# A change to a kernel

A Trainium2 kernel in raw Bass. Each change is traced through the code before it is run; then its result is given, and at the end why.

## The inputs

From the reference program:

~~~python
kernel_name = 'mk_gnn_preln_d2_gnn_r8_f19c20'
~~~

The reference program's inputs, by name, type and shape:

~~~text
x: float32 [6250, 128]
src: int32 [206250]
dst: int32 [206250]
edge_attr_64: float32 [206250, 64]
L0_gnn_W1: float32 [128, 128]
L0_gnn_b1: float32 [128]
L0_gnn_W2: float32 [128, 128]
L0_gnn_b2: float32 [128]
L1_gnn_u: float32 [64, 64]
L1_gnn_w1: float32 [256, 256]
L1_gnn_b1: float32 [256]
L1_gnn_w2: float32 [256, 256]
L1_gnn_b2: float32 [256]
L1_gnn_w3: float32 [256, 128]
L1_gnn_b3: float32 [128]
~~~

## The kernel

This version passes the check below. Parts that the changes do not touch are left out, as marked.

~~~python
import itertools
from contextlib import ExitStack
import concourse.bass as bass
from concourse import mybir
ALU = mybir.AluOpType
ACT = mybir.ActivationFunctionType
AX = mybir.AxisListType
F32 = mybir.dt.float32
F16 = mybir.dt.float16
I32 = mybir.dt.int32
I16 = mybir.dt.int16
P = 128
N, F = 6250, 128
# ... lines 14 to 26 left out
GN = GW * WN
NG = NW // GW
BG = 7
NB = NG // BG
BN = BG * GN
HG = HI // BG
BP = BN // PN
# ... lines 34 to 73 left out
def build(nc, x, src, dst, attr, W1, b1, W2, b2, u, w1, c1, w2, c2, w3, c3, out):
    with ExitStack() as top:
        def sb(name, shape, dt, ctx=top):
            return ctx.enter_context(nc.sbuf_tensor(name, shape, dt))
        def ps(name, shape, ctx):
            return ctx.enter_context(nc.psum_tensor(name, shape, F32))
        def sem(name, ctx=top):
            return ctx.enter_context(nc.semaphore(name))
# ... lines 82 to 127 left out
        def inverse_root(ch, y, root, d, t):
            ch.link(nc.vector.reciprocal(y, root))
            ch.link(nc.vector.tensor_tensor(t, y, y, ALU.mult))
            ch.link(nc.vector.tensor_tensor(t, t, d, ALU.mult))
            ch.link(nc.vector.tensor_scalar(t, t, -0.5, 1.5, ALU.mult, ALU.add))
            ch.link(nc.vector.tensor_tensor(y, y, t, ALU.mult))
# ... lines 134 to 171 left out
        def setup(ph):
# ... lines 173 to 293 left out
            def setup_sync(sp):
# ... lines 295 to 326 left out
                for n in range(UNITS_A):
                    load_unit(None, n // AU, n % AU)
                    if n == AU - 1:
# ... lines 330 to 334 left out
                        with nc.allow_non_contiguous_dma(reason="a bias, one element per partition"):
# ... lines 336 to 351 left out
            def setup_gpsimd(pool):
# ... lines 353 to 391 left out
                nc.gpsimd.tensor_scalar(sdis[:, :], dis[:, :], SC1, 0.0, ALU.mult, ALU.add).then_inc(s_sdis, 1)
# ... lines 393 to 415 left out
            def setup_vector(dve):
# ... lines 417 to 463 left out
                for n in range(UNITS_A):
# ... lines 465 to 488 left out
                    elif m == 19:
                        dve.wait_ge(s_root, 1)
                        inverse_root(ch, rstd[:, :], root[:, :], var[:, :], tmp[:, :])
                        nc.vector.scalar_tensor_tensor(out=shift[:, :], in0=mean_var[:, :, 0], scalar=-1.0,
                                                       in1=rstd[:, :], op0=ALU.mult, op1=ALU.mult).then_inc(s_shift, 1)
# ... lines 494 to 501 left out
                    elif m == 8:
                        dve.wait_ge(s_w, 32)
                        nc.vector.tensor_tensor(square[:, :], W1_sb[:, :], W1_sb[:, :], ALU.mult).then_inc(s_square, 1)
# ... lines 505 to 513 left out
                    elif m == 11:
                        for n, c in EDGES:
                            ch.step(nc.vector.tensor_copy(ql[0:n, c, 1], src_i[0:n, c]))
                            nc.vector.scalar_tensor_tensor(out=ql[0:n, c, 0], in0=dst_i[0:n, c], scalar=float(HI),
                                                           in1=hi_i[0:n, c], op0=ALU.mult, op1=ALU.add
                                                           ).then_inc(s_codes, 1)
                        ch.wait()
                    elif m == 20:
                        dve.wait_ge(s_recounted, HI)
                        ch.link(nc.vector.tensor_scalar(cnt2[:, :], sign2[:, :], 0.5, SR / 2.0, ALU.mult, ALU.add))
                        nc.vector.scalar_tensor_tensor(out=cnt[:, 0:HI], in0=cnt[:, 0:HI], scalar=float(SR),
                                                       in1=cnt2[:, :], op0=ALU.mult, op1=ALU.add).then_inc(s_first, 1)
# ... lines 526 to 559 left out
                    elif m == 21:
                        dve.wait_ge(s_norm, 1)
                        ch_b = Chain(dve, s_bound)
                        ch_b.link(nc.vector.tensor_scalar(bound[:, :], b1_sb[:, :], -1.0, None, ALU.mult))
                        ch_b.link(nc.vector.tensor_tensor(bound[:, :], bound[:, :], b1_sb[:, :], ALU.max))
                        ch_b.link(nc.vector.scalar_tensor_tensor(out=bound[:, :], in0=norm[:, :], scalar=float(F) ** 0.5,
                                                                 in1=bound[:, :], op0=ALU.mult, op1=ALU.add))
                    elif m == 30:
                        dve.wait_ge(s_bound, 4)
                        ch_b.n = 4
                        ch_b.link(nc.vector.tensor_scalar(inv2[:, :], bound[:, :], 1.0 / TOP, 1e-30, ALU.mult, ALU.max))
# ... lines 571 to 594 left out
            def setup_scalar(act):
                def count_rows(b):
                    for k in range(b * SB, (b + 1) * SB):
                        if k >= CR:
                            act.wait_ge(s_counted, k - CR + 1)
                        nc.scalar.activation(cmp[:, k % CR, :], heads_b[:, :], ACT.Sign, bias=tgt[:, k:k + 1], scale=-1.0,
# ... lines 601 to 603 left out
                    nc.scalar.activation(row_i[:, ks], sign[:, ks], ACT.Relu, bias=half[:, :], scale=0.5
                                         ).then_inc(s_rows_i, 1)
                    nc.scalar.activation(cnt[:, ks], sign[:, ks], ACT.Relu, bias=half[:, :], scale=0.5
                                         ).then_inc(s_row_f, 1)
                def recount_rows(b):
                    act.wait_ge(s_rows[b], 16 * SB)
                    for k in range(b * SB, (b + 1) * SB):
                        if k >= CR:
                            act.wait_ge(s_recounted, k - CR + 1)
                        nc.scalar.activation(again[:, k % CR, :], rows[:, k % (RB * SB), :], ACT.Sign,
                                             bias=tgt[:, k:k + 1], scale=-1.0, accum_out=sign2[:, k:k + 1]
# ... lines 615 to 636 left out
                for i, (k, n) in enumerate(BATCH):
                    for c in range(k, k + n):
                        ins = nc.scalar.activation(h[:, c, :], h[:, c, :], ACT.Relu, bias=shift[:, c:c + 1],
# ... lines 640 to 659 left out
                def scale(q):
# ... lines 661 to 663 left out
                    for c in range(n):
                        ins = nc.scalar.activation(scaled[:, q % 2, c, :], h[:, k + c, :], ACT.Identity,
# ... lines 666 to 727 left out
                    elif m == 21:
                        pe.wait_ge(s_first, 1)
                        nc.tensor.matmul(next_p[:, :], below[:, :], cnt[:, 0:HI], start=True, stop=False)
                        nc.tensor.matmul(next_p[:, :], corner[:, :], cnt[:, 1:HI + 1], start=False, stop=True
                                         ).then_inc(s_small_p, 2)
                        nc.tensor.transpose(firstT_p[:, :], cnt[:, 0:HI], ident[:, :]).then_inc(s_small_p, 1)
                    elif m == 23:
                        pe.wait_ge(s_next, 1)
                        nc.tensor.transpose(nextT_p[:, :], next_sb[:, :], ident[:, :]).then_inc(s_small_p, 1)
                    elif m == 25:
                        pe.wait_ge(s_dis, 1)
                        pe.wait_ge(s_mxT, 1)
                        nc.tensor.transpose(disT_p[:, :], dis[:, :], ident[:, :]).then_inc(s_small_p, 1)
                        nc.tensor.transpose(mx_p[:, :], mxT[:, :], ident[0:HI, 0:HI]).then_inc(s_small_p, 1)
                    elif m == 28:
                        pe.wait_ge(s_startT, 16)
                        pe.wait_ge(s_disT, 1)
                        nc.tensor.transpose(start_p[:, :], startT[:, 0:TP * PN:PN], ident[0:FETCHES, 0:FETCHES]
                                            ).then_inc(s_small_p, 1)
                def further():
                    rounds = attr_rounds(pe)
                    with pe.If(rounds > 1):
                        with pe.Fori(1, rounds) as r:
                            with pe.Fori(0, TURNS) as i:
                                for k in range(AU):
                                    sum_unit(r, i, k)
                return further
            return (setup_sync, setup_gpsimd, setup_vector, setup_scalar, setup_tensor), s_moved, s_summed
        with ExitStack() as ph:
            (setup_sync, setup_gpsimd, setup_vector, setup_scalar, setup_tensor), s_moved, s_summed = setup(ph)
        MOVED = UNITS_A * AQ + AS * AQ
        GP, GN4 = BN // 4, 4
        TURN = [NB - 2, NB - 1] + list(range(NB - 2))
        DONE = [BN * b // P for b in range(NB + 1)]
        UNITS = BG * GU
        WINDOWS = BG * GW
        M1, M2 = w1.shape[1] // P, w2.shape[1] // P
        assert M1 == M2 and DONE[NB] == HI
        KU = F + EF
        SLOPE = 0.01
        AFTER = (5, 9, 26, 29, 36, 43, 46)
        adj_all = sb("adj_all", [P, 2 * HI * BN + 2 * GU * UP * MV], F16)
        adj = adj_all[:, 0:2 * HI * BN].rearrange("p (b h n) -> p b h n", b=2, h=HI)
        mv = adj_all[:, 2 * HI * BN:2 * HI * BN + 2 * GU * UP * MV].rearrange(
            "p (b u w n) -> p b u w n", b=2, u=GU, w=UP)
        total = sb("total", [P, NP], F32)
        g2 = total[:, :].bitcast(F16).rearrange("p (c s f) -> p c s f", s=2, f=F)
        total2 = g_all[:, :, :, :].rearrange("p c s f -> p (c s f)").bitcast(F32)
        h0 = ql_1[:, :, :, :, :].rearrange("p h k s t -> p h (k s t)").rearrange("p h (c f) -> p h c f", f=F)
        uv = sb("uv", [P, 2, 4, F], F32)
        with ExitStack() as first:
            code = sb("code", [P, 2, 2, BP, 2], F16, first)
            st = sb("st", [P, 2, GU, UP, P], F16, first)
        z1 = sb("z1", [P, M1, BN], F32)
        a1 = sb("a1", [P, M1, BN], F32)
        z2 = sb("z2", [P, M2, BN], F32)
        a2 = sb("a2", [P, M2, BN], F32)
        hT = sb("hT2", [P, BN], F32)
        yT = sb("yT", [P, BN], F32)
        hl = sb("hl", [P, GN4, F], F32)
        xt = sb("xt", [P, 2, GN4, F], F32)
        late = adj_all[:, 2 * HI * BN:2 * HI * BN + 2 * GU * UP * MV].bitcast(F32)
        used = itertools.accumulate((2 * BN, F, M1 * P, M1 * P, M1 * P, M1 * M2 * P, M2 * F, F, GP, NB * 4), initial=0)
        cuts = list(used)
        assert cuts[-1] <= GU * UP * MV
        tot, W_sb, w1a, w1b, w1u, w2_sb, w3_sb, b2_row, dis_g, scale_out = (
            late[:, a:b] for a, b in zip(cuts, cuts[1:]))
        tot = tot.rearrange("p (h n) -> p h n", h=2)
        w1b, w1u, dis_g = w1b[0:EF, :], w1u[0:EF, :], dis_g[0:NB * 4, :]
        w2_sb = w2_sb.rearrange("p (m n) -> p m n", m=M1)
        w3_sb = w3_sb.rearrange("p (m n) -> p m n", m=M2)
        b1_row = sb("b1_row", [P, F], F32)
        u_sb = sb("u_sb", [EF, 1], F32)
        c1_sb = sb("c1_sb", [P, M1], F32)
        c2_sb = sb("c2_sb", [P, M2], F32)
        c3_sb = sb("c3_sb", [P, 1], F32)
        ident16 = sb("ident16", [P, P], F16)
        scale_own = sb("scale_own", [P, HI], F32)
        scale_next = sb("scale_next", [P, HI], F32)
        stats = sb("stats", [P, GN4, 6], F32)
        mean_var = sb("mean_var", [P, GN4, 2], F32)
        var, root, rstd, tmp, shift = (sb(f"{n}_l", [P, GN4], F32) for n in ("var", "root", "rstd", "tmp", "shift"))
        with ExitStack() as ph:
            loops_set = sem("loops_set", ph)
            win_p = ps("win_p", [P, 4, 512], ph)
            code_p = ps("code_p", [P, 2, 2, TP], ph)
            dense_p = ps("dense_p", [P, 2, 512], ph)
            lin_p = ps("lin_p", [P, 4, F], ph)
            zz_p = win_p[:, 0:2, 0:BN]
            turn_p = win_p[:, 2, 0:BN]
            yT_p = win_p[:, 3, 0:BN]
            y_p = win_p[0:GP, 0, 0:GN4 * F].rearrange("p (k f) -> p k f", f=F)
            s_w = sem("s_w2", ph)
            s_vec = sem("s_vec", ph)
            s_ident = sem("s_ident", ph)
            s_row = sem("s_row", ph)
            s_small = sem("s_small", ph)
            s_c1 = sem("s_c1", ph)
            s_pad = sem("s_pad2", ph)
            turned = sem("turned", ph)
            codes_ready = sem("codes_ready", ph)
            hot_ready = sem("hot_ready", ph)
            built = sem("built", ph)
            evicted = sem("evicted", ph)
            saved = [sem(f"saved{h}", ph) for h in range(2)]
            dense_done = sem("dense_done", ph)
            taken = sem("taken", ph)
            lin1_done = sem("lin1_done", ph)
            u_ready = sem("u_ready", ph)
            v_ready = sem("v_ready", ph)
            hi_ready = sem("hi_ready", ph)
            lo_ready = sem("lo_ready", ph)
            adj_ready = [sem(f"adj_ready{h}", ph) for h in range(2)]
            small_ready = [sem(f"small_ready{h}", ph) for h in range(2)]
            stored = [sem(f"stored{h}", ph) for h in range(2)]
            xh_ready = sem("xh_ready", ph)
            h_halved = sem("h_halved", ph)
            dense2_done = sem("dense2_done", ph)
            tot_ready = sem("tot_ready", ph)
            lin_done = sem("lin_done", ph)
            t_ready = sem("t_ready", ph)
            var_ready = sem("var_ready", ph)
            root_ready = sem("root_ready", ph)
            shift_ready = sem("shift_ready", ph)
            hl_ready = sem("hl_ready", ph)
            turn_done = sem("turn_done", ph)
            hT_ready = sem("hT_ready", ph)
            z1p_done = sem("z1p_done", ph)
            z1_ready = sem("z1_ready", ph)
            a1_ready = sem("a1_ready", ph)
            z2p_done = sem("z2p_done", ph)
            z2_ready = sem("z2_ready", ph)
            a2_ready = sem("a2_ready", ph)
            yT_done = sem("yT_done", ph)
            yT_ready = sem("yT_ready", ph)
            y_done = sem("y_done", ph)
            y_added = sem("y_added", ph)
            s_chain = sem("s_chain", ph)
            s_stage = sem("s_stage", ph)
            s_opened = sem("s_opened", ph)
            own_done = sem("own_done", ph)
            own_kept = sem("own_kept", ph)
            CHAIN = 16 + 3 * GN4
            W_LOADS = 10
            VECTORS = 3
            def next_stage(eng, n):
                eng.drain()
                eng.sem_inc(s_stage, 1)
                eng.wait_ge(s_stage, 5 * n)
            def open_general(eng):
                eng.drain()
                eng.sem_inc(s_opened, 1)
                eng.wait_ge(s_opened, 5)
            class Rounds:
                def __init__(self, layer):
                    self.layer = layer
                    self.turned = sem(f"turned_r{layer}", ph)
                    self.codes_ready = sem(f"codes_ready_r{layer}", ph)
                    self.hot_ready = sem(f"hot_ready_r{layer}", ph)
                    self.built = sem(f"built_r{layer}", ph)
                    self.evicted = sem(f"evicted_r{layer}", ph)
                    self.dense_done = sem(f"dense_done_r{layer}", ph)
                    self.taken = sem(f"taken_r{layer}", ph)
                    self.s_start = sem(f"s_start_r{layer}", ph)
                    self.indices = sem(f"indices_r{layer}", ph)
                    self.relative = sem(f"relative_r{layer}", ph)
                    self.fetched = [sem(f"fetched_r{layer}_{h}", ph) for h in range(2)]
                def gpsimd(self, pool, rounds):
                    def fetch(r, i, h):
                        gate(pool, self.turned, r * NB + i * 2 + (h + 1))
                        fetch_codes(pool, start_1, start_i1, ql_1, self.indices, self.fetched, r, i, h)
                    def subtract(r, i, h):
                        subtract_codes(pool, ql_1, self.fetched, self.relative, r, i, h)
                    def next_round(r):
                        nc.gpsimd.tensor_scalar(start_1[:, :], start_1[:, :], float(P), float(E), ALU.add, ALU.min
                                                ).then_inc(self.s_start, 1)
                        gate(pool, self.s_start, r + 2)
                    nc.gpsimd.tensor_copy(start_1[:, :], pstart[:, :]).then_inc(self.s_start, 1)
                    gate(pool, self.s_start, 1)
                    with pool.Fori(0, rounds) as r:
                        fetch(r, 0, 0)
                        with pool.Fori(0, NB // 2 - 1) as i:
                            fetch(r, i, 1)
                            subtract(r, i, 0)
# ... lines 912 to 917 left out
                def vector(self, dve, rounds, sums):
# ... lines 919 to 933 left out
                    def add_block(r, b):
                        dve.wait_ge(self.dense_done, r * NB + b + 2)
                        nc.vector.tensor_tensor(
                            sums[:, bass.ds(b * BN, BN)], sums[:, bass.ds(b * BN, BN)],
                            dense_p[:, bass.ds(b % 2, 1), 0:BN].rearrange("p b n -> p (b n)"), ALU.add
# ... lines 939 to 952 left out
                def scalar(self, act, rounds):
# ... lines 954 to 960 left out
                    def evict_block(r, b):
                        with act.Fori(0, BG) as j:
                            for k in range(GW):
                                gate(act, self.built, r * NW + b * (BG * GW) + j * GW + (2 * GW + k + 1))
                                nc.scalar.copy(
                                    adj[:, bass.ds(b % 2, 1), :, bass.ds(j * GN + k * WN, WN)]
# ... lines 967 to 978 left out
                def tensor(self, pe, rounds, g):
# ... lines 980 to 1001 left out
                    def multiply(half, j, k):
                        c = j * HG + k
                        for s in range(2):
                            ins = nc.tensor.matmul(dense_p[:, half, 0:BN], g[:, c, s, :], adj[:, half, c, :],
# ... lines 1006 to 1062 left out
            def _(sp):
                further = setup_sync(sp)
                def load_weights():
# ... lines 1066 to 1072 left out
                    with nc.allow_non_contiguous_dma(reason="vectors, one element per partition"):
                        sp.dma_start(u_sb[:, :], u[0:1, :].rearrange("a n -> n a")).then_inc(s_w, 16)
                        sp.dma_start(c1_sb[:, :], c1.rearrange("(m p) -> p m", p=P)).then_inc(s_w, 16)
# ... lines 1076 to 1078 left out
                        sp.dma_start(c2_sb[:, :], c2.rearrange("(m p) -> p m", p=P)).then_inc(s_vec, 16)
                def load_x(e):
                    b, h = TURN[e], e % 2
                    n = (min((b + 1) * BN, N) - b * BN) // GP
                    sp.dma_start(xt[0:GP, h, 0:n, :],
                                 x[b * BN:b * BN + n * GP, :].rearrange("(k p) f -> p k f", p=GP)
                                 ).then_inc(small_ready[h], 16)
                    if n < GN4:
                        sp.wait_ge(s_pad, 1)
                        sp.dma_start(xt[0:N - b * BN - n * GP, h, n, :], x[b * BN + n * GP:N, :]
                                     ).then_inc(small_ready[h], 16)
                def load_h(e):
                    b, h = TURN[e], e % 2
                    sp.dma_start(h0[:, h, :, :], h_d[b * BN:(b + 1) * BN, :].rearrange("(k p) f -> p k f", p=GP)
# ... lines 1093 to 1101 left out
                with sp.If(held["sp"] < 2):
                    load_x(0)
                    load_x(1)
                    for b in range(NB - 2):
                        sp.wait_ge(evicted, (b + 1) * WINDOWS)
                        sp.dma_start(adj_d[:, :, b * BN:(b + 1) * BN], adj[:, b % 2, :, :]).then_inc(saved[b % 2], 16)
# ... lines 1108 to 1112 left out
                    for e in range(2, NB):
                        sp.wait_ge(dense2_done, e - 1)
                        sp.wait_ge(saved[TURN[e] % 2], 16 * (TURN[e] // 2 + 1))
                        sp.dma_start(adj[:, e % 2, :, :], adj_d[:, :, TURN[e] * BN:(TURN[e] + 1) * BN]
# ... lines 1117 to 1128 left out
            def _(pool):
                setup_gpsimd(pool)
                def add_half(e):
                    h = e % 2
                    pool.wait_ge(small_ready[h], 32 * (e // 2 + 1) + (16 if h else 0))
                    nc.gpsimd.tensor_scalar(out=h0[:, h, :, :], in0=h0[:, h, :, :], scalar1=0.5, scalar2=0.0,
                                            op0=ALU.mult, op1=ALU.add).then_inc(h_halved, 1)
# ... lines 1136 to 1138 left out
                def store(e):
                    b, h = TURN[e], e % 2
                    n = (min((b + 1) * BN, N) - b * BN) // GP
                    pool.wait_ge(y_added, e + 1)
                    pool.dma_start(out[b * BN:b * BN + n * GP, :].rearrange("(k p) f -> p k f", p=GP),
                                   xt[0:GP, h, 0:n, :]).then_inc(stored[h], 16)
                    if n < GN4:
                        pool.dma_start(out[b * BN + n * GP:N, :], xt[0:N - b * BN - n * GP, h, n, :]
# ... lines 1147 to 1190 left out
            def _(dve):
                further = setup_vector(dve)
                def vectors():
                    nc.vector.tensor_scalar(scale_own[:, :], dis[:, :], inv[:, 0:1], None, ALU.mult).then_inc(s_ident, 1)
                    nc.vector.tensor_scalar(scale_next[:, :], dis[:, :], scale2[:, 0:1], None, ALU.mult
                                            ).then_inc(s_ident, 1)
                def small_vectors():
                    dve.wait_ge(s_small, 1)
                    dve.wait_ge(s_w, 16 * W_LOADS)
                    nc.vector.tensor_tensor(c1_sb[:, :], c1_sb[:, :], lin_p[:, 0, 0:M1], ALU.add).then_inc(s_c1, 1)
                    nc.vector.tensor_scalar(scale_out[0:GP, :], lin_p[0:GP, 1, 0:NB * 4], inv2[0:GP, 0:1], 0.5,
                                            ALU.mult, ALU.mult).then_inc(s_c1, 1)
                    nc.vector.tensor_scalar(b2_row[:, :], b2_row[:, :], 0.5, None, ALU.mult).then_inc(s_c1, 1)
                def add_bias(t):
# ... lines 1205 to 1208 left out
                    if t >= 2:
                        dve.wait_ge(lo_ready, t - 1)
                    for k in range(DONE[t + 1] - c):
                        ins = nc.vector.scalar_tensor_tensor(
                            out=uv[:, t % 2, k, :], in0=lin_p[:, k, :], scalar=scale_own[:, c + k:c + k + 1],
                            in1=b1_row[:, :], op0=ALU.mult, op1=ALU.add)
                    ins.then_inc(u_ready, 1)
                def low(t):
                    c, n = DONE[t], DONE[t + 1] - DONE[t]
                    dve.wait_ge(hi_ready, t + 1)
                    nc.vector.tensor_tensor(g2[:, c:c + n, 1, :], uv[:, t % 2, 0:n, :], g2[:, c:c + n, 0, :],
                                            ALU.subtract).then_inc(lo_ready, 1)
                def finish(e):
                    b, h = TURN[e], e % 2
                    step = [0]
                    def link(ins):
                        step[0] += 1
                        ins.then_inc(s_chain, 1)
                        dve.wait_ge(s_chain, e * CHAIN + step[0])
                    dve.wait_ge(lin_done, e + 1)
                    dve.wait_ge(s_c1, 3)
                    if e >= 1:
                        dve.wait_ge(turn_done, e)
                    for k in range(GN4):
                        ins = nc.vector.scalar_tensor_tensor(
                            out=hl[0:GP, k, :], in0=lin_p[0:GP, k, :], scalar=scale_out[0:GP, b * 4 + k:b * 4 + k + 1],
                            in1=b2_row[0:GP, :], op0=ALU.mult, op1=ALU.add).then_inc(t_ready, 1)
                    dve.wait_ge(t_ready, (e + 1) * GN4)
                    dve.wait_ge(xh_ready, e + 1)
                    link(nc.vector.scalar_tensor_tensor(out=xt[0:GP, h, :, :], in0=hl[0:GP, :, :], scalar=0.0,
                                                        in1=xt[0:GP, h, :, :], op0=ALU.max, op1=ALU.add))
                    for k in range(GN4):
                        step[0] += 1
                        nc.vector.bn_stats(stats[0:GP, k, :], xt[0:GP, h, k, :]).then_inc(s_chain, 1)
                    dve.wait_ge(s_chain, e * CHAIN + step[0])
                    for k in range(GN4):
                        step[0] += 1
                        nc.vector.bn_aggr(mean_var[0:GP, k, :], stats[0:GP, k, :]).then_inc(s_chain, 1)
                    dve.wait_ge(s_chain, e * CHAIN + step[0])
                    nc.vector.tensor_scalar(var[0:GP, :], mean_var[0:GP, :, 1], EPS, None, ALU.add
                                            ).then_inc(var_ready, 1)
                    dve.wait_ge(root_ready, e + 1)
                    link(nc.vector.reciprocal(rstd[0:GP, :], root[0:GP, :]))
                    link(nc.vector.tensor_tensor(tmp[0:GP, :], rstd[0:GP, :], rstd[0:GP, :], ALU.mult))
                    link(nc.vector.tensor_tensor(tmp[0:GP, :], tmp[0:GP, :], var[0:GP, :], ALU.mult))
                    link(nc.vector.tensor_scalar(tmp[0:GP, :], tmp[0:GP, :], -0.5, 1.5, ALU.mult, ALU.add))
                    link(nc.vector.tensor_tensor(rstd[0:GP, :], rstd[0:GP, :], tmp[0:GP, :], ALU.mult))
                    nc.vector.scalar_tensor_tensor(out=shift[0:GP, :], in0=mean_var[0:GP, :, 0], scalar=-1.0,
                                                   in1=rstd[0:GP, :], op0=ALU.mult, op1=ALU.mult
                                                   ).then_inc(shift_ready, 1)
                    dve.wait_ge(turn_done, e + 1)
                    nc.vector.tensor_copy(hT[:, :], turn_p[:, :]).then_inc(hT_ready, 1)
                    for z, a, z_ready, a_ready in ((z1, a1, z1_ready, a1_ready), (z2, a2, z2_ready, a2_ready)):
                        for q in range(M1):
                            dve.wait_ge(z_ready, e * M1 + (q + 1))
                            nc.vector.scalar_tensor_tensor(out=a[:, q, :], in0=z[:, q, :], scalar=SLOPE,
                                                           in1=z[:, q, :], op0=ALU.mult, op1=ALU.max
                                                           ).then_inc(a_ready, 1)
                    assert step[0] <= CHAIN
                    dve.sem_inc(s_chain, CHAIN - step[0])
                    dve.wait_ge(y_done, e + 1)
                    nc.vector.tensor_tensor(xt[0:GP, h, :, :], xt[0:GP, h, :, :], y_p[:, :, :], ALU.add
                                            ).then_inc(y_added, 1)
                nc.vector.memset(xt[:, 1, GN4 - 1, :], 0.0).then_inc(s_pad, 1)
                nc.vector.tensor_copy(ident16[:, :], ident[:, :]).then_inc(s_ident, 1)
                with dve.If(held["dve"] < 2):
                    for b in range(NB):
                        for j in range(BG):
                            if b == 1 and j == 1:
                                vectors()
                            if b >= 2 and j == 4:
                                add_bias(b - 2)
                            if b >= 3 and j == 1:
                                low(b - 3)
                            dve.wait_ge(codes_ready, b + 1)
                            i = b * BG + j
                            for u in range(GU):
                                if i >= 2:
                                    dve.wait_ge(built, (i - 2) * GW + (u + 1) * UW)
                                    make_rows(b, j, u)
                    low(NB - 3)
                    for t in (NB - 2, NB - 1):
                        add_bias(t)
                        low(t)
                    small_vectors()
                    for e in range(NB):
                        finish(e)
                with dve.Else():
                    further()
                    open_general(dve)
                    rounds = load_rounds(dve)
                    vectors()
                    next_stage(dve, 1)
                    general[0].vector(dve, rounds, total)
                    next_stage(dve, 2)
                    for t in range(NB):
                        add_bias(t)
                        low(t)
                    next_stage(dve, 3)
                    next_stage(dve, 4)
                    general[1].vector(dve, rounds, total2)
                    next_stage(dve, 5)
                    small_vectors()
                    for e in range(NB):
                        finish(e)
            @block.scalar
            def _(act):
                setup_scalar(act)
                def take_block(b):
                    act.wait_ge(dense_done, b + 1)
                    nc.scalar.copy(total[:, b * BN:(b + 1) * BN], dense_p[:, b % 2, 0:BN]).then_inc(taken, 1)
                def high(t):
                    c, n = DONE[t], DONE[t + 1] - DONE[t]
                    act.wait_ge(u_ready, t + 1)
                    act.wait_ge(s_ident, VECTORS)
                    for k in range(n):
                        ins = nc.scalar.activation(uv[:, t % 2, k, :], uv[:, t % 2, k, :], ACT.Relu,
                                                   scale=scale_next[:, c + k:c + k + 1])
                    ins.then_inc(v_ready, 1)
                    act.wait_ge(v_ready, t + 1)
                    nc.scalar.copy(g2[:, c:c + n, 0, :], uv[:, t % 2, 0:n, :]).then_inc(hi_ready, 1)
                def keep_own(sums, n):
                    for i, (k, m) in enumerate(BATCH):
                        act.wait_ge(own_done, n * len(BATCH) + i + 1)
                        nc.scalar.copy(sums[:, k * P:(k + m) * P], dense_p[:, i % 2, 0:m * P]).then_inc(own_kept, 1)
                def take(e):
                    act.wait_ge(dense2_done, e + 1)
                    if e >= 2:
                        act.wait_ge(lin_done, e - 1)
                    nc.scalar.copy(tot[:, e % 2, :], dense_p[:, e % 2, 0:BN]).then_inc(tot_ready, 1)
                def finish(e):
                    h = e % 2
                    act.wait_ge(var_ready, e + 1)
                    nc.scalar.activation(root[0:GP, :], var[0:GP, :], ACT.Sqrt).then_inc(root_ready, 1)
                    act.wait_ge(shift_ready, e + 1)
                    for k in range(GN4):
                        ins = nc.scalar.activation(hl[0:GP, k, :], xt[0:GP, h, k, :], ACT.Relu,
                                                   bias=shift[0:GP, k:k + 1], scale=rstd[0:GP, k:k + 1])
                    ins.then_inc(hl_ready, 1)
                    for z, bias, zp_done, z_ready in ((z1, c1_sb, z1p_done, z1_ready),
                                                      (z2, c2_sb, z2p_done, z2_ready)):
                        for q in range(M1):
                            act.wait_ge(zp_done, e * M1 + (q + 1))
                            nc.scalar.activation(z[:, q, :], zz_p[:, q, :], ACT.Identity,
                                                 bias=bias[:, q:q + 1]).then_inc(z_ready, 1)
                    act.wait_ge(yT_done, e + 1)
                    nc.scalar.activation(yT[:, :], yT_p[:, :], ACT.Identity, bias=c3_sb[:, 0:1]).then_inc(yT_ready, 1)
                with act.If(held["act"] < 2):
                    act.wait_ge(s_summed, UNITS_A + AU)
                    act.wait_ge(s_moved, MOVED)
                    for b in range(NB):
                        if b + 1 < NB:
                            take_codes(act, b + 1)
                        if b >= 2:
                            act.wait_ge(saved[b % 2], 16 * (b // 2))
                        for j in range(BG):
                            for k in range(GW):
                                n = b * WINDOWS + j * GW + k
                                act.wait_ge(built, n + 1)
                                nc.scalar.copy(adj[:, b % 2, :, j * GN + k * WN:j * GN + (k + 1) * WN],
                                               win_p[:, n % 4, 0:WP * MV].rearrange("p (h d) -> p h d", d=WN)
                                               ).then_inc(evicted, 1)
                            if b >= 2 and j == 1:
                                take_block(b - 2)
                            if b >= 2 and j == 5:
                                high(b - 2)
                    for t in (NB - 2, NB - 1):
                        take_block(t)
                        high(t)
                    act.wait_ge(s_vec, 16 * 2)
                    act.wait_ge(s_c1, 3)
                    for e in range(NB):
                        take(e)
                        finish(e)
                with act.Else():
                    open_general(act)
                    rounds = load_rounds(act)
                    keep_own(total, 0)
                    next_stage(act, 1)
                    general[0].scalar(act, rounds)
                    next_stage(act, 2)
                    for t in range(NB):
                        high(t)
                    next_stage(act, 3)
                    keep_own(total2, 1)
                    next_stage(act, 4)
                    general[1].scalar(act, rounds)
                    next_stage(act, 5)
                    act.wait_ge(s_vec, 16 * 2)
                    act.wait_ge(s_c1, 3)
                    for e in range(NB):
                        finish(e)
            @block.tensor
            def _(pe):
                further = setup_tensor(pe)
                def build_window(b, j, k):
                    i = b * BG + j
                    n = i * GW + k
# ... lines 1407 to 1417 left out
                def multiply(half, b, c, g, done):
                    for s in range(2):
                        ins = nc.tensor.matmul(dense_p[:, half, 0:BN], g[:, c, s, :], adj[:, half, c, :],
# ... lines 1421 to 1436 left out
                def small_products():
                    pe.wait_ge(s_w, 16 * W_LOADS)
                    for q in range(M1):
                        nc.tensor.matmul(lin_p[:, 0, q:q + 1], w1u[:, q * P:(q + 1) * P], u_sb[:, :],
                                         start=True, stop=True)
                    nc.tensor.transpose(lin_p[0:GP, 1, 0:NB * 4], dis_g[:, :], ident[0:NB * 4, 0:NB * 4]
                                        ).then_inc(s_small, 1)
                def sum_own(g, n):
                    for i, (k, m) in enumerate(BATCH):
                        if n * len(BATCH) + i >= 2:
                            pe.wait_ge(own_kept, n * len(BATCH) + i - 1)
                        for c in range(m):
                            for s in range(2):
                                ins = nc.tensor.matmul(dense_p[:, i % 2, c * P:(c + 1) * P], g[:, k + c, s, :],
                                                       ident16[:, :], start=(s == 0), stop=(s == 1))
                        ins.then_inc(own_done, 1)
                def stages(e, sums):
                    b, h = TURN[e], e % 2
                    def linear():
                        if e == 0:
                            pe.wait_ge(s_c1, 3)
                        else:
                            pe.wait_ge(t_ready, e * GN4)
                        if sums is None:
                            pe.wait_ge(tot_ready, e + 1)
                        for k in range(GN4):
                            of = (tot[:, h, k * GP:(k + 1) * GP] if sums is None
                                  else sums[:, b * BN + k * GP:b * BN + (k + 1) * GP])
                            ins = nc.tensor.matmul(lin_p[0:GP, k, :], of, W_sb[:, :], start=True, stop=True)
                        ins.then_inc(lin_done, 1)
                    def attributes():
                        if e >= 1:
                            pe.wait_ge(y_added, e)
                        for q in range(M1):
                            nc.tensor.matmul(zz_p[:, q, :], w1b[:, q * P:(q + 1) * P], agg[:, b * BN:(b + 1) * BN],
                                             start=True, stop=False)
                    def turn_back():
                        pe.wait_ge(hl_ready, e + 1)
                        if e >= 1:
                            pe.wait_ge(hT_ready, e)
                        for k in range(GN4):
                            ins = nc.tensor.transpose(turn_p[:, k * GP:(k + 1) * GP], hl[0:GP, k, :],
                                                      ident[0:GP, 0:GP])
                        ins.then_inc(turn_done, 1)
                    def mlp1():
                        pe.wait_ge(hT_ready, e + 1)
                        for q in range(M1):
                            nc.tensor.matmul(zz_p[:, q, :], w1a[:, q * P:(q + 1) * P], hT[:, :],
                                             start=False, stop=True).then_inc(z1p_done, 1)
                    def mlp2():
                        for k in range(M1):
                            pe.wait_ge(a1_ready, e * M1 + (k + 1))
                            for q in range(M2):
                                if k == 0 and q > 0:
                                    pe.wait_ge(z1_ready, e * M1 + (q + 1))
                                ins = nc.tensor.matmul(zz_p[:, q, :], w2_sb[:, k, q * P:(q + 1) * P],
                                                       a1[:, k, :], start=(k == 0), stop=(k == M1 - 1))
                                if k == M1 - 1:
                                    ins.then_inc(z2p_done, 1)
                    def mlp3():
                        for k in range(M2):
                            pe.wait_ge(a2_ready, e * M2 + (k + 1))
                            ins = nc.tensor.matmul(yT_p[:, :], w3_sb[:, k, :], a2[:, k, :],
                                                   start=(k == 0), stop=(k == M2 - 1))
                        ins.then_inc(yT_done, 1)
                    def turn_y():
                        pe.wait_ge(yT_ready, e + 1)
                        for k in range(GN4):
                            ins = nc.tensor.transpose(y_p[:, k, :], yT[:, k * GP:(k + 1) * GP], ident[:, :])
                        ins.then_inc(y_done, 1)
                    return [linear, attributes, turn_back, mlp1, mlp2, mlp3, turn_y]
                with pe.If(held["pe"] < 2):
                    for j in range(BG):
                        for k in range(GW):
                            build_window(0, j, k)
                    pe.wait_ge(s_moved, MOVED)
                    for b in range(1, NB):
                        if b + 1 < NB:
                            turn_codes(pe, b + 1)
                        for j in range(BG):
                            for k in range(GW):
                                build_window(b, j, k)
                                if j == 0 and k == GW - HG:
                                    open_block(b - 1)
                                if k >= GW - HG:
                                    multiply((b - 1) % 2, b - 1, j * HG + k - (GW - HG), g_all, dense_done)
                            if b >= 2 and j == 2:
                                pe.wait_ge(taken, b - 1)
                                first_linear(b - 2)
                    open_block(NB - 1)
                    for c in range(HI):
                        multiply(1, NB - 1, c, g_all, dense_done)
                        if c == 12:
                            pe.wait_ge(taken, NB - 1)
                            first_linear(NB - 2)
                    for e in range(NB):
                        if e >= 2:
                            pe.wait_ge(adj_ready[e % 2], 16 * (e // 2))
                            pe.wait_ge(tot_ready, e - 1)
                        between = stages(e - 1, None) if e else []
                        for c in range(HI):
                            if e == 0 and c in DONE[:NB]:
                                pe.wait_ge(lo_ready, DONE.index(c) + 1)
                            if e == 1 and c == 0:
                                pe.wait_ge(taken, NB)
                            multiply(e % 2, TURN[e], c, g2, dense2_done)
                            if e == 0 and c == 8:
                                pe.wait_ge(taken, NB)
                                first_linear(NB - 1)
                            if e == 0 and c == 20:
                                pe.wait_ge(u_ready, NB)
                                small_products()
                            if c in AFTER and AFTER.index(c) < len(between):
                                between[AFTER.index(c)]()
                    for stage in stages(NB - 1, None):
                        stage()
                with pe.Else():
                    further()
                    open_general(pe)
                    rounds = load_rounds(pe)
                    pe.wait_ge(s_ident, 1)
                    sum_own(g_all, 0)
                    next_stage(pe, 1)
                    general[0].tensor(pe, rounds, g_all)
                    next_stage(pe, 2)
                    for t in range(NB):
                        first_linear(t)
                    next_stage(pe, 3)
                    sum_own(g2, 1)
                    next_stage(pe, 4)
                    general[1].tensor(pe, rounds, g2)
                    next_stage(pe, 5)
                    small_products()
                    for e in range(NB):
                        for stage in stages(e, total2):
                            stage()
_INS = ['x', 'src', 'dst', 'edge_attr_64', 'L0_gnn_W1', 'L0_gnn_b1', 'L0_gnn_W2', 'L0_gnn_b2', 'L1_gnn_u',
        'L1_gnn_w1', 'L1_gnn_b1', 'L1_gnn_w2', 'L1_gnn_b2', 'L1_gnn_w3', 'L1_gnn_b3']
def kernel(**inputs):
    import numpy as _np
    import concourse.bacc as _bacc
    from concourse import mybir as _mybir
    from concourse.bass_utils import run_bass_kernel_spmd as _run
    nc = _bacc.Bacc("TRN2", target_bir_lowering=False, num_devices=1)
    arrays, args = {}, []
    for name in _INS:
        a = _np.ascontiguousarray(inputs[name])
        arrays[f"in_{name}_dram"] = a
        args.append(nc.dram_tensor(f"in_{name}_dram", a.shape, _mybir.dt.from_np(a.dtype), kind="ExternalInput").ap())
    out = nc.dram_tensor("out_0_dram", (6250, 128), _mybir.dt.float32, kind="ExternalOutput").ap()
    build(nc, *args, out)
    r = _run(nc, [arrays], core_ids=[0])
    return r.results[0]["out_0_dram"]
~~~

## The check

Each version is built for the chip and then run in the instruction-level simulator with its race detector on. The run must end, and the outputs must be finite and agree with the reference within bounds. A version can fail by a data race, a semaphore race, a deadlock, NaN or inf, wrong values, a read of memory that it has not written, or a refusal by the build. The simulator fills memory that was never written with NaN and refuses most reads of bytes that still belong to an earlier tile.

## Change 1, to the kernel above

~~~diff
--- before.py
+++ after.py
@@ -778,9 +778,7 @@
         with ExitStack() as first:
             code = sb("code", [P, 2, 2, BP, 2], F16, first)
             st = sb("st", [P, 2, GU, UP, P], F16, first)
-        z1 = sb("z1", [P, M1, BN], F32)
         a1 = sb("a1", [P, M1, BN], F32)
-        z2 = sb("z2", [P, M2, BN], F32)
         a2 = sb("a2", [P, M2, BN], F32)
         hT = sb("hT2", [P, BN], F32)
         yT = sb("yT", [P, BN], F32)
@@ -853,10 +851,8 @@
             turn_done = sem("turn_done", ph)
             hT_ready = sem("hT_ready", ph)
             z1p_done = sem("z1p_done", ph)
-            z1_ready = sem("z1_ready", ph)
             a1_ready = sem("a1_ready", ph)
             z2p_done = sem("z2p_done", ph)
-            z2_ready = sem("z2_ready", ph)
             a2_ready = sem("a2_ready", ph)
             yT_done = sem("yT_done", ph)
             yT_ready = sem("yT_ready", ph)
@@ -1258,12 +1254,6 @@
                                                    ).then_inc(shift_ready, 1)
                     dve.wait_ge(turn_done, e + 1)
                     nc.vector.tensor_copy(hT[:, :], turn_p[:, :]).then_inc(hT_ready, 1)
-                    for z, a, z_ready, a_ready in ((z1, a1, z1_ready, a1_ready), (z2, a2, z2_ready, a2_ready)):
-                        for q in range(M1):
-                            dve.wait_ge(z_ready, e * M1 + (q + 1))
-                            nc.vector.scalar_tensor_tensor(out=a[:, q, :], in0=z[:, q, :], scalar=SLOPE,
-                                                           in1=z[:, q, :], op0=ALU.mult, op1=ALU.max
-                                                           ).then_inc(a_ready, 1)
                     assert step[0] <= CHAIN
                     dve.sem_inc(s_chain, CHAIN - step[0])
                     dve.wait_ge(y_done, e + 1)
@@ -1345,12 +1335,12 @@
                         ins = nc.scalar.activation(hl[0:GP, k, :], xt[0:GP, h, k, :], ACT.Relu,
                                                    bias=shift[0:GP, k:k + 1], scale=rstd[0:GP, k:k + 1])
                     ins.then_inc(hl_ready, 1)
-                    for z, bias, zp_done, z_ready in ((z1, c1_sb, z1p_done, z1_ready),
-                                                      (z2, c2_sb, z2p_done, z2_ready)):
+                    for a, bias, zp_done, a_ready in ((a1, c1_sb, z1p_done, a1_ready),
+                                                      (a2, c2_sb, z2p_done, a2_ready)):
                         for q in range(M1):
                             act.wait_ge(zp_done, e * M1 + (q + 1))
-                            nc.scalar.activation(z[:, q, :], zz_p[:, q, :], ACT.Identity,
-                                                 bias=bias[:, q:q + 1]).then_inc(z_ready, 1)
+                            nc.scalar.activation(a[:, q, :], zz_p[:, q, :], ACT.Prelu, alpha=SLOPE,
+                                                 bias=bias[:, q:q + 1]).then_inc(a_ready, 1)
                     act.wait_ge(yT_done, e + 1)
                     nc.scalar.activation(yT[:, :], yT_p[:, :], ACT.Identity, bias=c3_sb[:, 0:1]).then_inc(yT_ready, 1)
                 with act.If(held["act"] < 2):
@@ -1488,7 +1478,7 @@
                             pe.wait_ge(a1_ready, e * M1 + (k + 1))
                             for q in range(M2):
                                 if k == 0 and q > 0:
-                                    pe.wait_ge(z1_ready, e * M1 + (q + 1))
+                                    pe.wait_ge(a1_ready, e * M1 + (q + 1))
                                 ins = nc.tensor.matmul(zz_p[:, q, :], w2_sb[:, k, q * P:(q + 1) * P],
                                                        a1[:, k, :], start=(k == 0), stop=(k == M1 - 1))
                                 if k == M1 - 1:
~~~

### Trace

**Step 1. The hunks.**
- Hunk 1 drops the SBUF tensors `z1` and `z2`. They stood right after the `first` block that holds `code` and `st`.
- Hunk 2 drops the semaphores `z1_ready` and `z2_ready`.
- Hunk 3 drops the DVE loop `z -> a`, with its waits on `z_ready` and its increments of `a_ready`.
- Hunk 4 has ACT read `zz_p[:, q, :]` (PSUM), apply `ACT.Prelu, alpha=SLOPE`, write `a1`/`a2` and increment `a1_ready`/`a2_ready`.
- Hunk 5 moves one PE wait in `mlp2` from `z1_ready` to `a1_ready`.

**Step 2. Hunks 4 and 5, handshakes.** `zz_p = win_p[:, 0:2, 0:BN]` gives M1 = 2 and one bank per q, since each `win_p` row is 512 fp32 = 2 KiB.
- e=0: ACT waits `z1p_done` 1, writes `a1[:,0]`, `a1_ready`=1; then `z1p_done` 2, `a1_ready`=2.
- PE in `mlp2`, k=0, q=0: waits `a1_ready` 1, which means bank 0 has been read, then overwrites bank 0.
- q=1: waits `a1_ready` 2, so bank 1 has been read. For k=1 the wait of 2 is already met.
- e=7 uses 15 and 16; e=13 uses 27 and 28.

The only incrementer is now ACT, M1 per e. Does ACT overwrite `a1` while PE still reads it? The e+1 write waits `z1p_done`, raised by a matmul behind `mlp2` of e on PE. The Trainium skill's TensorE page says matmuls start and complete in program order, so that is closed. `a2` closes likewise through `z2p_done`.

**Step 3. Hunk 3, waits that left DVE.** After the `hT` copy DVE goes straight to `dve.wait_ge(y_done, e + 1)`. Does anything lose an order? `y_done` follows `yT_ready`, which follows all ACT work of this e, including its reads of `xt` and `shift`. `hT` is rewritten only after `turn_done` e+2, behind `mlp1` of e on PE. The chain count is 1+4+4+5 = 14, CHAIN = 28, and `sem_inc` adds 14 after every link was waited on. No order is lost.

**Step 4. The Prelu operand and value.** `bias` is a `[P,1]` SBUF operand, the input is PSUM, the output is SBUF fp32. Slope 0.01 on the negative side equals `max(0.01 z, z)`. The skill names Prelu with the instruction's `alpha`, though it also remarks that its alternate wirings are not reachable from a kernel; how the builder treats that is not shown. No fault is claimed here.

**Step 5. Hunk 1, placement.** `code` and `st` are entered in `first`, and that `with` closes before the next `sb(...)`. Their bytes are then free, so the tensors allocated next lie over them. `z1, a1, z2, a2, hT, yT, hl` were first in that region, and all are used only in the final stages. Which tensors come into the region when 2 of them go? The order after `hl` is `xt`, `b1_row`, `u_sb`, `c1_sb`, and so on, `ident16`, `scale_own`. Sizes are needed.

**Step 6. Sizes.** Lines 14 to 26 are left out, so constants come from printed uses.
- HI is taken as 49: 6250 nodes in rows of 128, and BG = 7 divides it.
- BN·NB = 6272 from `DONE[NB] == HI`. BN ≤ 512, BN = 7·GN and NB even fit BN = 448, NB = 14, GP = 112 (BN = 392 is the alternative, tried below).
- `h0` views `ql_1` as 4 × 128 elements per h, with partitions equal to GP, as `load_h` needs. So k·s·t = 512. t = 2 from `ql[..., 0]` and `ql[..., 1]`; s = P since `next_round` advances `start_1` by `float(P)`; hence k = 2.
- Thus a block has 2·112 = 224 pieces: BP = 224, PN = 2.
- A group has GN/PN = 32 pieces, so GU·UP = 32. MV = HI·PN = 98 gives 32·98 = 3136, and the `cuts` sum is 896+128+768+512+256+128+112+56 = 2856, inside the assert.

Bytes per partition: `code` 2·2·224·2·2 = 3584; `st` 2·32·128·2 = 16384. With base 0, `st` covers 3584 to 19968.

**Step 7. Layout before and after.** `z1`, `a1`, `z2`, `a2` are 2·448·4 = 3584 each, `hT` and `yT` 1792 each, `hl` 2048, `xt` 2·4·128·4 = 4096.
- Before: 4·3584 + 2·1792 + 2048 = 19968, so `xt` began exactly where `st` ended.
- After: 2·3584 + 3584 + 2048 = 12800. `xt` is 12800 to 16896 and `b1_row` 16896 to 17408, followed by `u_sb`, `c1_sb`, `ident16`, `scale_own`.

All of these now lie inside `st`, in its second buffer (11776 to 19968). With BN = 392 instead, `st` would be 3136 to 17472 and `xt` 11456 to 15552: the same overlap.

**Step 8. Are the two uses apart in time?** Early writes of `xt`: DVE `memset(xt[:, 1, GN4 - 1, :], 0.0)` before the `If`, and on SP `load_x(0)` and `load_x(1)`, first things in the `If`, before any `evicted` wait. `load_x` waits only `s_pad`, and only for the short block (TURN[1] = 13: 426 nodes, n = 3, 90 left). Meanwhile DVE runs `make_rows(b, j, u)` for b = 0 to 13 under `built`, and PE builds windows. Those bodies are left out, but `st`, doubled by group and shaped by GU, UP, is what row building fills. Nothing printed orders the `xt` DMA against that use: `small_ready` is waited on only at the end. A middle trip, b=7, rewrites buffer 1, so the x loaded there is lost before `finish` adds it. `ident16`, `scale_own` and `b1_row` meet the same fate.

**Step 9. Weighing.** The semaphore rewiring holds. The fault is that shrinking the overlay by 7168 bytes moves early-loaded tensors under the live `st`. Wrong values or NaN would follow too, but an unordered DMA write to `xt` beside engine accesses of `st` is met first. The forecast is a data race in SBUF, resting on the derived sizes and on the freed region being reused from its start.

Verdict before the run: it fails with a data race (chance of passing: 14 in 100).

### Result

The version failed with a data race.

~~~text
RaceCondition: Single-core race (core 0)
WRITE(st) without proper synchronization with prior op WRITE(xt) that updates small_ready0 to 16, but this WRITE only waited on small_ready0 >= 0. The prior op is SDMA packets on HWDGE queue of SP (qSPDynamicHW) engines 0,1,2,3,4,5,6,7,8,9,10,11,12,13,14,15 (#81 on engine 0).
Prior Instruction I-259 :  SP DMACopy out=[dt.float32@xt_set:[[1024, 112], [128, 4], [1, 128]]] in=[dt.float32@in_x_dram_set+688128:[[128, 112], [14336, 4], [1, 128]]] queue=qSPDynamicHW mode=Copy oob_is_err=True cce_op=AluOpType.bypass single_packet=False ant_dge_precooked=True  update:S[small_ready0]+=16
Current Instruction I-4297 : DVE TensorTensor out=[dt.float16@st_set+4096:[[8192, 128], [1, 2048]]] in=[dt.float16@iota_lo_set:[[128, 128], [0, 16], [1, 128]], dt.float16@code_set+512:[[1792, 128], [2, 16], [0, 64], [1, 2]]] op=AluOpType.is_equal 
~~~

## Why change 1 failed

Another version passed the same check. Against the failing version (the hunks that bear on the fault; 5 others are left out):

~~~diff
--- before.py
+++ after.py
@@ -778,7 +778,9 @@
         with ExitStack() as first:
             code = sb("code", [P, 2, 2, BP, 2], F16, first)
             st = sb("st", [P, 2, GU, UP, P], F16, first)
+        z1 = sb("z1", [P, M1, BN], F32)
         a1 = sb("a1", [P, M1, BN], F32)
+        z2 = sb("z2", [P, M2, BN], F32)
         a2 = sb("a2", [P, M2, BN], F32)
         hT = sb("hT2", [P, BN], F32)
         yT = sb("yT", [P, BN], F32)
~~~

`code` and `st` belong to the `first` stack, which closes before the next `sb(...)`, so later tensors are laid over their bytes. Taking `code` at 0, it holds 3584 bytes per partition and `st` 16384, ending at 19968. Before the change `z1, a1, z2, a2, hT, yT, hl` filled exactly 19968 bytes, so `xt` began where `st` ended. Without `z1` and `z2` (7168 bytes) `xt` begins at 12800, inside the second buffer of `st`.

`load_x(0)` sends x rows to `xt` half 0 (12800 to 14848) early; its source offset 688128 is 5376 rows, block 12. I-4297 writes `st` from element 4096, bytes 11776 to 15872. DVE has not waited on `small_ready0`, so nothing orders the DMA and that write.

Re-adding `z1` and `z2` in hunk 1 puts `xt` back past `st`, which cures it. The deciding rule, that a write by a DMA of SP and a write by an engine to the same bytes need a wait between them, is shown by the message; the overlap comes from the code. A chip would be harmed: row building rewrites that buffer in later groups, so the loaded x is lost before `finish` adds it (not run).

The trace in hindsight. Steps 7 and 8 decided it, adding up the layout and then asking whether both uses are apart in time. The message confirms the guessed sizes of step 6: `code` rows of 1792 fp16 (3584 bytes), `st` rows of 8192 fp16 (16384 bytes), GP = 112, and block 12 starting at row 5376, hence BN = 448. Step 8 rested on the left-out `make_rows`; I-4297 shows a DVE `is_equal` filling `st`, as supposed. The pair named is two writes. Step 4's doubt is half settled: the build took the `ACT.Prelu` instruction, but this run stopped at the race, so it compared no values. The fate of `ident16`, `b1_row` and `scale_own` was not reported; in the passing version they lie past `st`.

To carry over. When a change deletes tensors allocated after a closed scope, add up the bytes again and see which later tensors slide onto the scope's former bytes. Then check whether any of them is written, for example by an early DMA, while the scope's tensors are still in use.
